# A change to a kernel

A Trainium2 kernel in Tile for eight cores. Each change is traced through the code before it is run; then its result is given, and at the end why.

## The inputs

From the reference program:

~~~python
kernel_name = 'mk_hybrid_d1_jaxref_r4_b17724'
~~~

The reference program's inputs, by name, type and shape, before any split over the cores:

~~~text
L0_attn_a_x: bfloat16 [4, 2048, 256]
L0_attn_a_Wq: bfloat16 [256, 256]
L0_attn_a_Wk: bfloat16 [256, 256]
L0_attn_a_Wv: bfloat16 [256, 256]
L0_attn_a_Wo: bfloat16 [256, 256]
L0_attn_b_Wq: bfloat16 [256, 256]
L0_attn_b_bq: bfloat16 [256]
L0_attn_b_Wk: bfloat16 [256, 256]
L0_attn_b_bk: bfloat16 [256]
L0_attn_b_Wv: bfloat16 [256, 256]
L0_attn_b_bv: bfloat16 [256]
L0_ffn_W_r: bfloat16 [256, 256]
L0_ffn_W_k: bfloat16 [256, 256]
L0_ffn_W_v: bfloat16 [256, 256]
L0_ffn_mu_r: bfloat16 [256]
L0_ffn_mu_k: bfloat16 [256]
~~~

## The kernel

This version passes the check below.

~~~python
import numpy as np
from contextlib import ExitStack
import concourse.bass as bass
import concourse.tile as tile
from concourse import mybir
from concourse.libnrt import CoreAddress
from concourse.replica_groups import get_dma_mask_from_physical, logical_to_physical_core_id
AF = mybir.ActivationFunctionType
ALU = mybir.AluOpType
AX = mybir.AxisListType
f32 = mybir.dt.float32
i32 = mybir.dt.int32
bf = mybir.dt.bfloat16
POOL = mybir.EngineType.Pool
D = 256
T = 2048
NB = 16
EPS = 1e-5
NEG = -30000.0
WARM = 384
def input_shard_spec():
    ab = ("core_a", "core_b")
    return {
        "L0_attn_a_x": (ab, None, None),
        "L0_attn_a_Wq": ("hbm", None),
        "L0_attn_a_Wk": ("hbm", None),
        "L0_attn_a_Wv": ("hbm", None),
        "L0_attn_a_Wo": (None, "hbm"),
    }
def _bf16(a):
    import ml_dtypes
    return np.asarray(a, dtype=ml_dtypes.bfloat16)
def _tables():
    pos = np.arange(T)
    rows = np.stack([np.ones(T), (pos // 8) * 8, pos % 8]).astype(np.float32)
    sel = np.zeros((8, 3, 2, 256), np.float32)
    for r in range(8):
        g = r & 1
        for i in range(8):
            slope = np.float64(2.0) ** (-8.0 * (8 * g + i + 1) / 16)
            slope = np.float64(np.float32(slope))
            parts = []
            rem = slope
            for _ in range(3):
                p = np.float64(_bf16(rem))
                parts.append(p)
                rem = rem - p
            c0 = (i // 4) * 128 + (i % 4) * 32
            for k, p in enumerate(parts):
                sel[r, 0, 0, c0 + 16 + 2 * k] = p
                sel[r, 0, 0, c0 + 17 + 2 * k] = p
                sel[r, 1, 0, c0 + 22 + 2 * k] = -1
                sel[r, 2, 0, c0 + 23 + 2 * k] = -1
                sel[r, 1, 1, c0 + 16 + 2 * k] = 1
                sel[r, 2, 1, c0 + 17 + 2 * k] = 1
                sel[r, 0, 1, c0 + 22 + 2 * k] = p
                sel[r, 0, 1, c0 + 23 + 2 * k] = p
            sel[r, 0, 1, c0 + 28] = 1
    csel = np.zeros((128, 3, 128), np.float32)
    csum = np.zeros((128, 32), np.float32)
    for j in range(4):
        for e, (c1, c2, c3) in enumerate([(-0.5, -2, 0), (-0.5, 0, 0), (-0.5, 2, 0), (0, 0, 0.125)]):
            csel[32 * j : 32 * j + 16, :, 32 * j + 28 + e] = [c1, c2, c3]
        csum[32 * j : 32 * j + 16, j] = 1
    p = np.arange(128)[:, None]
    j = np.arange(128)[None]
    diag = np.where(p > j, NEG, 0.0)
    jj = np.arange(256)[None]
    maskq = np.where((jj >= p) & (jj <= p + 128), 0.0, NEG)
    cc = np.concatenate([np.arange(64), np.arange(128, 192)])[None]
    keep = (cc >= p % 64) & (cc <= p % 64 + 128)
    tabs = np.concatenate([np.eye(128), diag, diag.T, csel.reshape(128, 384), np.where(keep, 0.0, NEG), keep, maskq, csum], axis=1)
    return rows, sel, tabs
def kernel(tc, ins, outs):
    nc = tc.nc
    with ExitStack() as es:
        const = es.enter_context(tc.sbuf_pool(name="const", bufs=1))
        _build(tc, nc, ins, outs[0], es, const)
def _build(tc, nc, ins, out, es, const):
    rows, sel, tabs = _tables()
    pid = nc.sync.partition_id()
    wk = es.enter_context(tc.sbuf_pool(name="wk", bufs=2))
    pp = es.enter_context(tc.sbuf_pool(name="pp", bufs=4))
    ps_s = es.enter_context(tc.psum_pool(name="ps_s", bufs=3))
    ps_m = es.enter_context(tc.psum_pool(name="ps_m", bufs=1))
    def mm(o, l, r, start=True, stop=True, **kw):
        return nc.tensor.matmul(o, l, r, start=start, stop=stop, skip_group_check=True, **kw)
    def ctile(shape, dt, name, tag=None):
        return const.tile(shape, dt, name=name, tag=tag or name)
    def chain(a, b):
        tc.add_manual_dep(a.ins, b.ins.name, mybir.DependencyInfo(
            mybir.DependencyClass.NoSync, mybir.DependencyReason.SCHED_ONLY), reason="concurrent row or column tiles")
    alt = [0, 0]
    fast = [0]
    keep_warm = [1]
    def misc(shape, dt, name):
        alt[1] += 1
        if alt[0] and alt[1] % 2:
            n = int(np.prod(shape[1:])) * (2 if dt == bf else 4)
            assert n <= 2048
            t = ps_s.tile([128, 4096 // (2 if dt == bf else 4)], dt, name=name + "s", tag="s")
            v = t[0 : shape[0], 0 : n // (2 if dt == bf else 4)]
            if len(shape) == 3:
                v = v.rearrange("p (a b) -> p a b", a=shape[1])
            elif len(shape) == 4:
                v = v.rearrange("p (a b c) -> p a b c", a=shape[1], b=shape[2])
            return v
        return ps_m.tile(shape, dt, name=name, tag="misc")
    V, S, G = nc.vector, nc.scalar, nc.gpsimd
    pend = []
    nxt = []
    def s_tile():
        return ps_s.tile([128, 2, 512], f32, name="s")
    def step(emit_s, emit_pv):
        first = nxt.pop() if nxt else s_tile()
        pend.append((emit_pv, emit_s(first, s_tile())))
        if len(pend) > 1:
            return drain(1)
    def run(steps):
        last = None
        for st in steps:
            last = step(*st) or last
        return last
    def heat(v):
        for j in range(4):
            mm(v[32 * j : 32 * j + 32, :], ident[:, 0:32], wsrc[:, 0 : v.shape[-1]], tile_position=(0, 32 * j))
    def warm():
        t = s_tile()
        heat(t[:, 0, 0:WARM])
        nxt.append(t)
    def drain(n=None):
        last = None
        for _ in range(len(pend) if n is None else n):
            f, st = pend.pop(0)
            last = f(st)
        return last
    x_in = ins["L0_attn_a_x"]
    xr = x_in[0].rearrange("(n p) d -> p n d", p=128)
    x_tm = ctile([128, NB, D], bf, "x_tm", "tA")
    wnat = ctile([128, 3, D], bf, "wnat")
    tabt = ctile([128, tabs.shape[1]], bf, "tabt")
    tabh = nc.inline_tensor(np.ascontiguousarray(_bf16(tabs)), name="tb_tabs")
    prow = ctile([3, T], bf, "prow", "tP")
    prh = nc.inline_tensor(_bf16(rows), name="tb_prow")
    selh = nc.inline_tensor(_bf16(sel.reshape(24, 512)), name="tb_sel")
    selt = ctile([3, 2, 256], bf, "selt")
    nc.sync.dma_start(out=x_tm[:, 0:2, :], in_=xr[:, 0:2, :])
    nc.scalar.dma_start(out=x_tm[:, 2:4, :], in_=xr[:, 2:4, :])
    nc.sync.dma_start(out=tabt[:], in_=tabh[:, :])
    for i, nm in enumerate(["Wq", "Wk", "Wv"]):
        [nc.sync, nc.scalar, nc.sync][i].dma_start(out=wnat[:, i, :], in_=ins["L0_attn_a_" + nm][:, :])
    nc.scalar.dma_start(out=prow[:], in_=prh[:, :])
    nc.sync.dma_start(out=selt[:].rearrange("a b c -> a (b c)"), in_=selh[bass.ds(pid * 3, 3), :])
    for i in range(1, 4):
        nc.scalar.dma_start(out=x_tm[:, 4 * i : 4 * i + 4, :], in_=xr[:, 4 * i : 4 * i + 4, :])
    ident = tabt[:, 0:128]
    mneg = tabt[:, 128:256]
    mnegT = tabt[:, 256:384]
    cselt = [tabt[:, 384 + 128 * i : 512 + 128 * i] for i in range(3)]
    maskt = tabt[:, 768:896].rearrange("p (c e) -> p c e", e=64)
    keept = tabt[:, 896:1024].rearrange("p (c e) -> p c e", e=64)
    maskq = tabt[:, 1024:1280]
    csum = tabt[:, 1280:1312]
    wsrc = ctile([128, 512], bf, "wsrc")
    V.memset(wsrc[:], 0.0)
    def rsqrt(var, n, y, tag):
        v = wk.tile([128, 8], f32, name="ve" + tag)
        u = wk.tile([128, 8], f32, name="u" + tag)
        h = wk.tile([128, 8], i32, name="h" + tag)
        v, u, h = v[:, 0:n], u[:, 0:n], h[:, 0:n]
        V.tensor_scalar(v, var, EPS, None, ALU.add)
        V.tensor_scalar(h, v.bitcast(i32), 1, None, ALU.arith_shift_right)
        V.tensor_scalar(y.bitcast(i32), h, -1.0, float(0x5F3759DF), ALU.mult, ALU.add)
        for _ in range(2):
            V.tensor_tensor(u, v, y, ALU.mult)
            V.scalar_tensor_tensor(u, u, -0.5, y, ALU.mult, ALU.mult)
            V.scalar_tensor_tensor(y, u, 1.5, y, ALU.add, ALU.mult)
    def stats(src, mv, tag):
        st = wk.tile([128, 6], f32, name="st" + tag, bufs=4)
        V.bn_stats(st[:], src)
        V.bn_aggr(mv, st[:])
    def ln_blocks(src, n, dst, tag):
        mv = wk.tile([128, 8, 2], f32, name="mv" + tag)
        rs = wk.tile([128, 8], f32, name="rs" + tag)
        for i in range(n):
            stats(src(i), mv[:, i, :], tag)
        rsqrt(mv[:, 0:n, 1], n, rs[:, 0:n], tag)
        for i in range(n):
            V.tensor_scalar(dst(i), src(i), mv[:, i, 0:1], rs[:, i : i + 1], ALU.subtract, ALU.mult)
    wTp = ctile([128, 2, 2, 256], bf, "wTp")
    wvT = ctile([128, 2, 128], bf, "wvT")
    V.memset(wTp[:], 0.0)
    for c in range(2):
        pt = misc([128, 3, 128], bf, "ptw")
        for i in range(3):
            nc.tensor.transpose(pt[:, i, :], wnat[:, i, c * 128 : (c + 1) * 128], ident)
        dq = wTp[:, c, 0, :].rearrange("p (h e) -> p h e", e=32)[:, :, 0:16]
        dk = wTp[:, c, 1, :].rearrange("p (h e) -> p h e", e=32)[:, :, 0:16]
        S.mul(dq, pt[:, 0, :].rearrange("p (h e) -> p h e", e=16), 0.25)
        S.copy(dk, pt[:, 1, :].rearrange("p (h e) -> p h e", e=16))
        S.copy(wvT[:, c, :], pt[:, 2, :])
    wod = ctile([128, 2, 128], bf, "wod")
    woT = ctile([128, D], bf, "woT")
    nc.scalar.dma_start(out=wod[:], in_=ins["L0_attn_a_Wo"][:, :].rearrange("(a p) d -> p a d", p=128))
    xnT = ctile([128, 2, T], bf, "xnT", "tX")
    QTb = ctile([128, 2, T], bf, "QTb", "tQ")
    QTa = ctile([128, 2, T], bf, "QTa", "tU")
    KTa = ctile([128, 2, T], bf, "KTa", "tW")
    Vaug = ctile([128, NB, 8, 32], bf, "Vaug", "tY")
    mpad = ctile([128, 2, 128], bf, "mpad")
    krun = ctile([1, 2, 4], f32, "krun")
    flags = ctile([1, 8], i32, "flags")
    V.memset(krun[:], 0.0)
    yl = [ctile([128, 2, 7, D], bf, "yl0"), ctile([128, 2, 4, D], bf, "yl1")]
    xl = [ctile([128, 7, D], bf, "xl0"), ctile([128, 4, D], bf, "xl1")]
    gath = tc.dram_tile([4, T, D], bf, name="gath")
    G.memset(mpad[:], 0.0)
    G.memset(Vaug[:, :, :, 16:32], 1.0)
    cc = es.enter_context(
        tc.collective(replica_groups=[list(range(8))], shared_outs=[yl[0][:], yl[1][:], gath[:, :, :]], sems=5))
    sem_y = cc.sems[0:2]
    sem_g = cc.sems[2:5]
    def send(arm, target, dst, src, sem):
        base = arm.logical - arm.logical % 8
        ph = logical_to_physical_core_id(base + target)
        pa = CoreAddress.from_physical(ph)
        mask = get_dma_mask_from_physical(arm.pa.phys, ph)
        cc.remote_dma(dst, src, remote_sem=sem, pid=pa.pnc, routing_id=pa.rid, dma_engine_mask=mask)
    def increments(arm, sender, target):
        base = arm.logical - arm.logical % 8
        a = logical_to_physical_core_id(base + sender)
        b = logical_to_physical_core_id(base + target)
        return bin(get_dma_mask_from_physical(a, b)).count("1")
    def max_steps(b, gr, pe_mask):
        w = 128 * (b + 1)
        bs = slice(128 * b, 128 * b + 128)
        col = mpad[:, gr, :].rearrange("p (h e) -> p h e", e=32)[:, :, 28:29]
        for pr in range(2):
            cp = col[:, 2 * pr : 2 * pr + 2, :]
            for k0 in range(0, w, 512):
                kw = min(512, w - k0)
                ts = s_tile()
                for jj in range(2):
                    j = 2 * pr + jj
                    r = slice(32 * j, 32 * j + 32)
                    mm(ts[:, jj, 0:kw], QTb[r, gr, bs], KTa[r, gr, k0 : k0 + kw], tile_position=(32 * j, 0))
                if k0 + kw == w and pe_mask:
                    for jj in range(2):
                        mm(ts[:, jj, kw - 128 : kw], ident, mnegT, start=False)
                elif k0 + kw == w:
                    V.tensor_tensor(ts[:, :, kw - 128 : kw], ts[:, :, kw - 128 : kw],
                                    mnegT.unsqueeze(1).to_broadcast([128, 2, 128]), ALU.add)
                if k0 == 0:
                    V.tensor_reduce(cp, ts[:, :, 0:kw], AX.X, ALU.max, negate=True)
                else:
                    m2 = wk.tile([128, 2, 1], bf, name="m2")
                    V.tensor_reduce(m2[:], ts[:, :, 0:kw], AX.X, ALU.max, negate=True)
                    V.tensor_tensor(cp, cp, m2[:], ALU.min)
            if pr == 0:
                yield
        pc = misc([128, 128], f32, "pcm")
        mm(pc[:], mpad[:, gr, :], ident)
        V.tensor_tensor(QTa[:, gr, bs], pc[:], QTb[:, gr, bs], ALU.add)
        yield
    def true_max(b, gr):
        for _ in max_steps(b, gr, False):
            pass
    def proj(t):
        sl = slice(512 * t, 512 * t + 512)
        xn = wk.tile([128, 4, D], bf, name="xn")
        ln_blocks(lambda i: x_tm[:, 4 * t + i, :], 4, lambda i: xn[:, i, :], "a")
        for c in range(2):
            pt = misc([128, 512], bf, "ptx")
            for i in range(4):
                nc.tensor.transpose(pt[:, i * 128 : (i + 1) * 128], xn[:, i, c * 128 : (c + 1) * 128], ident)
            (S.copy if t < 2 else V.tensor_copy)(xnT[:, c, sl], pt[:])
            yield
        for gr in range(2):
            gs = slice(128 * gr, 128 * gr + 128)
            pq = misc([128, 512], f32, "pq")
            for c in range(2):
                mm(pq[:], wTp[:, c, 0, gs], xnT[:, c, sl], start=c == 0, stop=False)
            mm(pq[:], selt[:, 0, gs], prow[:, sl], start=False)
            S.copy(QTb[:, gr, sl], pq[:])
            yield
            pk = misc([128, 512], f32, "pk")
            for c in range(2):
                mm(pk[:], wTp[:, c, 1, gs], xnT[:, c, sl], start=c == 0, stop=False)
            mm(pk[:], selt[:, 1, gs], prow[:, sl], start=False)
            S.copy(KTa[:, gr, sl], pk[:])
            yield
    def prep_wo():
        for gr in range(2):
            wop = misc([128, D], bf, "wop")
            nc.tensor.transpose(wop[:, 0:128], wod[:, gr, :], ident)
            V.tensor_copy(woT[:, 128 * gr : 128 * gr + 128], wop[:, 0:128])
            yield
    def proj_v(t):
        pv = misc([128, 4, 128], f32, "pv")
        for i in range(4):
            b = 4 * t + i
            for c in range(2):
                mm(pv[:, i, :], xnT[:, c, b * 128 : (b + 1) * 128], wvT[:, c, :], start=c == 0, stop=c == 1)
        S.copy(Vaug[:, 4 * t : 4 * t + 4, :, 0:16], pv[:].rearrange("p b (h e) -> p b h e", e=16))
        yield
    def stat_a(t):
        sl = slice(512 * t, 512 * t + 512)
        mx = wk.tile([128, 2], bf, name="mx")
        for gr in range(2):
            Ps = wk.tile([128, 3, 512], bf, name="P123")
            V.tensor_tensor(Ps[:, 2, :], KTa[:, gr, sl], KTa[:, gr, sl], ALU.mult)
            if t > 0:
                V.tensor_tensor(Ps[:, 1, :], QTb[:, gr, sl], QTb[:, gr, sl], ALU.mult)
                V.tensor_tensor(Ps[:, 0, :], QTb[:, gr, sl], KTa[:, gr, sl], ALU.mult)
            pc = misc([128, 512], f32, "pc")
            lst = [2] if t == 0 else [0, 1, 2]
            for i in lst:
                mm(pc[:], cselt[i], Ps[:, i, :], start=i == lst[0], stop=i == 2)
            if t > 0:
                V.tensor_tensor(QTa[:, gr, sl], pc[:], QTb[:, gr, sl], ALU.add)
            V.tensor_reduce(mx[:, gr : gr + 1], pc[:], AX.X, ALU.max)
            yield
        prw = misc([1, 2, 128], f32, "prw")
        for gr in range(2):
            mm(prw[:, gr, :], mx[:, gr : gr + 1], ident)
        def heads(e):
            return prw[:].rearrange("p g (j e) -> p g j e", e=32)[:, :, :, e]
        V.tensor_tensor(krun[:], krun[:], heads(31), ALU.max)
        if t > 0:
            fa = wk.tile([1, 2, 4], f32, name="fa")
            V.tensor_tensor(fa[:], krun[:], heads(29), ALU.add)
            V.scalar_tensor_tensor(fa[:], fa[:], 68.0 / 74.0, heads(30), ALU.mult, ALU.max)
            fm = wk.tile([1, 1], f32, name="fm")
            V.tensor_reduce(fm[:], fa[:].rearrange("p a b -> p (a b)"), AX.X, ALU.max)
            V.tensor_scalar(flags[:, t - 1 : t], fm[:], 68.0, None, ALU.is_gt)
        yield
    def seq(*gens):
        for g in gens:
            yield from g
    def pull(g, n=1000, until=None):
        for _ in range(n):
            v = next(g, "end")
            if isinstance(v, tuple) or v == "end" or (until and v == until):
                return v
    def drive(steps, g, per=1):
        for st in steps:
            run([st])
            pull(g, per)
    ENG = [mybir.EngineType.PE, mybir.EngineType.DVE]
    def guard_a(t):
        unsafe = nc.values_load(flags[0:1, t - 1 : t], engines=ENG, min_val=0, max_val=1)
        with tc.If(unsafe == 1):
            for gr in range(2):
                for b in range(4 * t, 4 * t + 4):
                    true_max(b, gr)
    atms = {}
    def attn_steps(t):
        atm = wk.tile([128, 4, 128], bf, name="atm")
        atms[t] = atm
        out_ = []
        for gr in range(2):
            accs = []
            for kb in range(4 * t + 4):
                out_.append(a_step(atm, accs, t, gr, kb))
        return out_
    ytms = {}
    def out_proj(t, atm):
        pt = ps_s.tile([128, 8, 128], bf, name="pat", tag="s")
        for b in range(4):
            nc.tensor.transpose(pt[:, b, :], atm[:, b, :], ident)
        aT = wk.tile([128, 4, 128], bf, name="aT")
        V.tensor_copy(aT[:], pt[:, 0:4, :])
        py = ps_s.tile([128, 4, D], f32, name="py", tag="s")
        for b in range(4):
            mm(py[:, b, :], aT[:, b, :], woT[:])
        ytm = wk.tile([128, 4, D], bf, name="ytm")
        ytms[t] = ytm
        V.tensor_copy(ytm[:, 0:2, :], py[:, 0:2, :])
        V.tensor_copy(ytm[:, 2:4, :], py[:, 2:4, :])
    def a_step(atm, accs, qt, gr, kb):
        off = max(0, kb - 4 * qt) * 128
        w = 512 - off
        q0 = qt * 512 + off
        def emit_s(*ts):
            m = None
            for j in (2, 3, 0, 1):
                r = slice(32 * j, 32 * j + 32)
                m0, m = m, mm(ts[j // 2][:, j % 2, 0:w], KTa[r, gr, kb * 128 : (kb + 1) * 128], QTa[r, gr, q0 : q0 + w],
                              tile_position=(32 * j, 0))
                if m0 is not None:
                    chain(m, m0)
            if kb >= 4 * qt:
                for j in range(4):
                    m0, m = m, mm(ts[j // 2][:, j % 2, 0:128], ident, mneg, start=False)
                    chain(m, m0)
            Ps = []
            for pr in range(2):
                P = pp.tile([128, 2, 512], bf, name="P")
                S.activation(P[:, :, 0:w], ts[pr][:, :, 0:w], AF.Exp)
                Ps.append(P)
            return Ps
        def emit_pv(Ps):
            if not accs:
                accs.append(ps_m.tile([128, 512], f32, name="acc", tag="acc"))
            acc = accs[0]
            last = None
            for j in (2, 3, 0, 1):
                m0, last = last, mm(acc[32 * j : 32 * j + 32, off:512], Vaug[:, kb, gr * 4 + j, :], Ps[j // 2][:, j % 2, 0:w],
                          start=kb == 0, stop=kb == 4 * qt + 3, tile_position=(0, 32 * j))
                if m0 is not None:
                    chain(last, m0)
            if kb == 4 * qt + 3:
                with tc.high_priority():
                    ot = wk.tile([128, 512], bf, name="ot")
                    V.tensor_copy(ot[:], acc[:])
                    pt = ps_m.tile([128, 4, 4, 32], bf, name="pto", tag="acc")
                    for b in range(4):
                        nc.tensor.transpose(pt[:, b, :, :], ot[:, b * 128 : (b + 1) * 128], ident)
                    rc = wk.tile([128, 4, 4, 1], f32, name="rc")
                    V.reciprocal(rc[:], pt[:, :, :, 16:17])
                    V.tensor_tensor(
                        atm[:, :, gr * 64 : gr * 64 + 64].rearrange("p b (h e) -> p b h e", e=16),
                        pt[:, :, :, 0:16], rc[:].to_broadcast([128, 4, 4, 16]), ALU.mult)
                    if gr == 1:
                        out_proj(qt, atm)
            elif kb < 4 * qt and keep_warm[0]:
                warm()
            return last
        return emit_s, emit_pv
    def exchange(ts_, wait_seg=None):
        for arm in tc.SwitchCoreId([POOL], n=128):
            r = arm.logical % 8
            g = r & 1
            for t in ts_:
                for tg in range(2):
                    for si, (f, n) in enumerate([(5 * tg, 7), (10 + 2 * tg, 4)]):
                        b0, b1 = max(4 * t, f), min(4 * t + 4, f + n)
                        if b0 < b1:
                            send(arm, r - g + tg, yl[si][:, g, b0 - f : b1 - f, :], ytms[t][:, b0 - 4 * t : b1 - 4 * t, :],
                                 sem_y[0 if t < 3 else 1])
            if wait_seg is not None:
                tot = 0
                for tt in (range(3) if wait_seg == 0 else [3]):
                    for f, n in [(5 * g, 7), (10 + 2 * g, 4)]:
                        if max(4 * tt, f) < min(4 * tt + 4, f + n):
                            tot += increments(arm, r - g, r) + increments(arm, r - g + 1, r)
                cc.wait_inc(sem_y[wait_seg], tot, acquire=[yl[0][:], yl[1][:]] if wait_seg == 0 else [yl[1][:]])
    W = {}
    def prep_weights():
        def load_w(name, eng):
            t = wk.tile([128, 2, D], bf, name="wld", tag="wld", bufs=4)
            eng.dma_start(out=t[:], in_=ins[name][:, :].rearrange("(a p) d -> p a d", p=128))
            return t
        def wT(t, dst_copy):
            for c in range(2):
                pt = misc([128, D], bf, "ptw2")
                for a in range(2):
                    nc.tensor.transpose(pt[:, a * 128 : (a + 1) * 128], t[:, a, c * 128 : (c + 1) * 128], ident)
                dst_copy(c, pt)
                yield
        mu = ctile([128, 2, 2], bf, "mu")
        for i, nm in enumerate(["mu_r", "mu_k"]):
            nc.sync.dma_start(out=mu[:, i, :], in_=ins["L0_ffn_" + nm][:].rearrange("(c p) -> p c", p=128))
        muf = ctile([128, 2, 2, 2], f32, "muf")
        V.tensor_copy(muf[:, :, :, 0], mu[:])
        V.tensor_scalar(muf[:, :, :, 1], mu[:], -1.0, 1.0, ALU.mult, ALU.add)
        for nm, sh in [("wr", [128, 2, 2, D]), ("wk", [128, 2, 2, D]), ("wvf", [128, 2, D]),
                       ("wb", [128, 2, 2, 512]), ("wbv", [128, 2, D]), ("brow", [1, 2, D]), ("bpad", [1, 2, 512]),
                       ("ones", [1, 128]), ("bvb", [128, D])]:
            W[nm] = ctile(sh, bf, "W" + nm)
        W["bcol"] = ctile([128, 2, 4], f32, "Wbcol")
        def scaled(dst, i):
            def f(c, pt):
                for s in range(2):
                    V.tensor_scalar(dst[:, c, s, :], pt[:], muf[:, i, c, s : s + 1], None, ALU.mult)
            return f
        yield from wT(load_w("L0_ffn_W_r", nc.sync), scaled(W["wr"], 0))
        yield from wT(load_w("L0_ffn_W_k", nc.sync), scaled(W["wk"], 1))
        yield from wT(load_w("L0_ffn_W_v", nc.sync), lambda c, pt: V.tensor_scalar(W["wvf"][:, c, :], pt[:], 0.5, None, ALU.mult))
        G.memset(W["wb"][:], 0.0)
        for i, nm in enumerate(["L0_attn_b_Wq", "L0_attn_b_Wk"]):
            t = load_w(nm, nc.sync)
            for c in range(2):
                d = W["wb"][:, i, c, :].rearrange("p (h e) -> p h e", e=32)[:, :, 0:16]
                V.tensor_scalar(d, t[:, c, :].rearrange("p (h e) -> p h e", e=16), 0.25 if i == 0 else 1.0, None, ALU.mult)
        nc.sync.dma_start(out=W["wbv"][:], in_=ins["L0_attn_b_Wv"][:, :].rearrange("(a p) d -> p a d", p=128))
        nc.sync.dma_start(out=W["bvb"][:], in_=ins["L0_attn_b_bv"][:].unsqueeze(0).to_broadcast([128, D]))
        for i, nm in enumerate(["bq", "bk"]):
            nc.sync.dma_start(out=W["brow"][:, i, :], in_=ins["L0_attn_b_" + nm][:].unsqueeze(0))
        bp = W["bpad"]
        G.memset(bp[:], 0.0)
        G.memset(W["ones"][:], 1.0)
        for i in range(2):
            V.tensor_scalar(bp[:, i, :].rearrange("p (h e) -> p h e", e=32)[:, :, 0:16],
                            W["brow"][:, i, :].rearrange("p (h e) -> p h e", e=16), 0.25 if i == 0 else 1.0, None, ALU.mult)
        G.memset(bp[:, 1, :].rearrange("p (h e) -> p h e", e=32)[:, :, 16:17], 1.0)
        pb = misc([128, 8], f32, "pb")
        for i in range(2):
            for hg in range(4):
                mm(pb[:, 4 * i + hg : 4 * i + hg + 1], bp[:, i, hg * 128 : hg * 128 + 128], W["ones"][:, 0:1])
        V.tensor_copy(W["bcol"][:].rearrange("p a b -> p (a b)"), pb[:])
        yield
    def load_xl():
        gs = pid % 2
        xf = x_in[0]
        nc.sync.dma_start(out=xl[0][:], in_=xf[bass.ds(gs * 640, 896), :].rearrange("(n p) d -> p n d", p=128))
        nc.sync.dma_start(out=xl[1][:], in_=xf[bass.ds(gs * 256 + 1280, 512), :].rearrange("(n p) d -> p n d", p=128))
    o_tm = {}
    sqp = ctile([128, 2], bf, "sqp")
    def guard_c(si, c_max):
        pfl = misc([1, 128], f32, "pfl")
        mm(pfl[:], sqp[:, si : si + 1], ident)
        fmc = wk.tile([1, 1], f32, name="fmc")
        V.tensor_reduce(fmc[:], pfl[:], AX.X, ALU.max)
        V.tensor_scalar(flags[:, 4 + si : 5 + si], fmc[:], 60.0 * 60.0, None, ALU.is_gt)
        unsafe = nc.values_load(flags[0:1, 4 + si : 5 + si], engines=ENG, min_val=0, max_val=1)
        with tc.If(unsafe == 1):
            c_max()
    def segment(si, nb, nq, o0, W):
        m = 7 if si == 0 else 4
        sx = str(si)
        x1 = ctile([128, m, D], bf, "x1" + sx, "tA" if si == 0 else "x1" + sx)
        n1 = ctile([128, m, D], bf, "n1" + sx)
        nT = ctile([128, 2, 1 + 128 * m], bf, "nT" + sx)
        kact = ctile([128, 2, 128 * m], bf, "kact" + sx, "tP" if si == 0 else "kact1")
        x2 = ctile([128, m, D], bf, "x2" + sx)
        ob = ctile([128, m, D], bf, "o_tm" + sx)
        o_tm[si] = ob
        if si == 0:
            Qb = ctile([128, 4, 896], bf, "Qb", "tQ")
            Kb = ctile([128, 4, 896], bf, "Kb")
            VL = ctile([128, 7, 16, 32], bf, "VL")
            VU = ctile([128, 7, 16, 32], bf, "VU")
            otb = ctile([128, 4, 768], bf, "otb")
        else:
            halves = []
            for tg in ["tU", "tW", "tY"]:
                t = ctile([128, 4096], bf, "seg1" + tg, tg)
                halves += [t[:, 0:2048], t[:, 2048:4096]]
            Qb, Kb, otb = [h.rearrange("p (a b) -> p a b", a=4) for h in (halves[0], halves[1], halves[5])]
            VL, VU = [h.rearrange("p (a b c) -> p a b c", a=4, b=16) for h in halves[2:4]]
        def pairs(n, f=0):
            return [(b, min(2, n - b)) for b in range(f, n, 2)]
        for ap, val in [(nT[:, :, 0:1], 0.0), (VL[0:64, 0:nb, :, 16:32], 1.0), (VU[64:128, 0:nb, :, 16:32], 1.0),
                        (VL[64:128, 0:nb, :, :], 0.0), (VU[0:64, 0:nb, :, :], 0.0)]:
            tc.keep_in_program_order(G.memset(ap, val))
        mvs = ctile([128, 3, m, 2], f32, "mvs" + sx)
        rss = ctile([128, 3, m], f32, "rss" + sx)
        def evac(dst, src):
            (S.copy if fast[0] else V.tensor_copy)(dst, src)
        def norm_T(k, src, b, n):
            for i in range(b, b + n):
                V.tensor_scalar(n1[:, i, :], src[:, i, :], mvs[:, k, i, 0:1], rss[:, k, i : i + 1], ALU.subtract, ALU.mult)
            pt = misc([128, 2, 256], bf, "ptn")
            for i in range(n):
                for c in range(2):
                    nc.tensor.transpose(pt[:, c, i * 128 : (i + 1) * 128], n1[:, b + i, c * 128 : (c + 1) * 128], ident)
            evac(nT[:, :, 1 + b * 128 : 1 + (b + n) * 128], pt[:, :, 0 : n * 128])
        def groups(n, f=0):
            ps = pairs(n, f)
            return [ps[0:2], ps[2:]] if len(ps) > 2 else [ps]
        def rs_group(k, g):
            f, l = g[0][0], g[-1][0] + g[-1][1]
            rsqrt(mvs[:, k, f:l, 1], l - f, rss[:, k, f:l], "g")
        def ffn_k(b, n):
            t0 = b * 128
            w = n * 128
            pk = misc([128, 2, 256], f32, "pkf")
            for o in range(2):
                k = 0
                for c in range(2):
                    for s in range(2):
                        mm(pk[:, o, 0:w], W["wk"][:, c, s, o * 128 : (o + 1) * 128], nT[:, c, 1 + t0 - s : 1 + t0 - s + w],
                           start=k == 0, stop=k == 3)
                        k += 1
            kr = wk.tile([128, 2, 256], bf, name="kr")
            if fast[0]:
                S.activation(kr[:, :, 0:w], pk[:, :, 0:w], AF.Relu)
            else:
                V.tensor_scalar(kr[:, :, 0:w], pk[:, :, 0:w], 0.0, None, ALU.max)
            V.tensor_tensor(kact[:, :, t0 : t0 + w], kr[:, :, 0:w], kr[:, :, 0:w], ALU.mult)
        def ffn_r(b, n):
            pr = misc([128, 2, D], f32, "prf")
            for i in range(n):
                k = 0
                for c in range(2):
                    for s in range(2):
                        c0 = 1 + (b + i) * 128 - s
                        mm(pr[:, i, :], nT[:, c, c0 : c0 + 128], W["wr"][:, c, s, :], start=k == 0, stop=k == 3)
                        k += 1
            sg = wk.tile([128, 2, D], bf, name="sg", bufs=4)
            with tc.high_priority():
                S.activation(sg[:, 0:n, :], pr[:, 0:n, :], AF.Tanh, scale=0.5)
            return sg
        def ffn_v(b, n, sg, src, dst):
            pv = misc([128, 2, D], f32, "pvf")
            for i in range(n):
                for c in range(2):
                    mm(pv[:, i, :], kact[:, c, (b + i) * 128 : (b + i + 1) * 128], W["wvf"][:, c, :], start=c == 0, stop=c == 1)
            u = wk.tile([128, 2, D], bf, name="uf")
            V.scalar_tensor_tensor(u[:, 0:n, :], sg[:, 0:n, :], 1.0, pv[:, 0:n, :], ALU.add, ALU.mult)
            V.tensor_tensor(dst, u[:, 0:n, :], src[:, b : b + n, :], ALU.add)
        gs_ = groups(nb)
        for g in gs_:
            for b, n in g:
                V.tensor_tensor(x1[:, b : b + n, :], yl[si][:, 0, b : b + n, :], yl[si][:, 1, b : b + n, :], ALU.add)
                V.tensor_tensor(x1[:, b : b + n, :], x1[:, b : b + n, :], xl[si][:, b : b + n, :], ALU.add)
                for i in range(b, b + n):
                    stats(x1[:, i, :], mvs[:, 0, i, :], "g")
                yield None
            rs_group(0, g)
        for g in gs_:
            for b, n in g:
                norm_T(0, x1, b, n)
                yield None
            sgs = []
            for b, n in g:
                ffn_k(b, n)
                yield None
                sgs.append(ffn_r(b, n))
                yield None
            for (b, n), sg in zip(g, sgs):
                ffn_v(b, n, sg, x1, x2[:, b : b + n, :])
                for i in range(b, b + n):
                    stats(x2[:, i, :], mvs[:, 1, i, :], "g")
                yield None
            rs_group(1, g)
        yield "proj"
        np_ = len(pairs(nb))
        sqm = ctile([128, 2, np_], f32, "sqm" + sx)
        for g in gs_:
            for b, n in g:
                norm_T(1, x2, b, n)
                yield None
            for b, n in g:
                w = n * 128
                t0 = 1 + b * 128
                for i, dstt in enumerate([Qb, Kb]):
                    if alt[0] and fast[0]:
                        parts = [(0, 4, ps_s.tile([128, 4, 256], f32, name="pqb", tag="s"))]
                    else:
                        parts = [(0, 2, misc([128, 2, 256], f32, "pqb")), (2, 4, misc([128, 2, 256], f32, "pqb"))]
                    for h0, h1, pq in parts:
                        for hg in range(h0, h1):
                            for c in range(2):
                                mm(pq[:, hg - h0, 0:w], W["wb"][:, i, c, hg * 128 : (hg + 1) * 128], nT[:, c, t0 : t0 + w],
                                   start=c == 0, stop=c == 1)
                        if i == 0 and fast[0]:
                            for hg in range(h0, h1):
                                S.activation(dstt[:, hg, b * 128 : b * 128 + w], pq[:, hg - h0, 0:w], AF.Identity,
                                             bias=W["bcol"][:, i, hg : hg + 1])
                        else:
                            V.tensor_tensor(dstt[:, h0:h1, b * 128 : b * 128 + w], pq[:, :, 0:w],
                                            W["bcol"][:, i, h0:h1].unsqueeze(2).to_broadcast([128, h1 - h0, w]), ALU.add)
                        yield None
                psq = misc([128, 2, 256], f32, "psq")
                for i, dstt in enumerate([Qb, Kb]):
                    sq = wk.tile([128, 4, 256], bf, name="sq")
                    V.tensor_tensor(sq[:, :, 0:w], dstt[:, :, b * 128 : b * 128 + w], dstt[:, :, b * 128 : b * 128 + w], ALU.mult)
                    for hg in range(4):
                        mm(psq[32 * hg : 32 * hg + 32, i, 0:w], csum, sq[:, hg, 0:w], tile_position=(0, 32 * hg))
                V.tensor_reduce(sqm[:, :, b // 2], psq[:, :, 0:w], AX.X, ALU.max)
                yield None
                pv = misc([128, 2, D], f32, "pvb")
                for i in range(n):
                    for c in range(2):
                        mm(pv[:, i, :], nT[:, c, t0 + i * 128 : t0 + (i + 1) * 128], W["wbv"][:, c, :], start=c == 0, stop=c == 1)
                pvr = pv[:, 0:n, :].rearrange("p b (h e) -> p b h e", e=16)
                for dst, r in ((VL, slice(0, 64)), (VU, slice(64, 128))):
                    V.tensor_tensor(dst[r, b : b + n, :, 0:16], pvr[r],
                                    W["bvb"][r].rearrange("p (h e) -> p h e", e=16).unsqueeze(1).to_broadcast([64, n, 16, 16]),
                                    ALU.add)
                yield None
        yield "guard"
        def norms():
            sqr = wk.tile([128, 2], f32, name="sqr")
            V.tensor_reduce(sqr[:], sqm[:], AX.X, ALU.max)
            V.tensor_tensor(sqp[:, si : si + 1], sqr[:, 0:1], sqr[:, 1:2], ALU.mult)
            yield None
        def c_true_max():
            for lb in range(nq):
                k0, k1 = max(lb * 128 - 64, 0), min(lb * 128 + 192, 128 * nb)
                f = k0 - (lb * 128 - 64)
                for hg in range(4):
                    ts = [s_tile(), s_tile()]
                    mp = wk.tile([128, 128], bf, name="mpc")
                    V.memset(mp[:], 0.0)
                    for j in range(4):
                        r = slice(32 * j, 32 * j + 32)
                        mm(ts[j // 2][:, j % 2, 0 : k1 - k0], Qb[r, hg, lb * 128 : lb * 128 + 128], Kb[r, hg, k0:k1],
                           tile_position=(32 * j, 0))
                    for pr in range(2):
                        V.tensor_tensor(ts[pr][:, :, 0 : k1 - k0], ts[pr][:, :, 0 : k1 - k0],
                                        maskq[:, f : f + k1 - k0].unsqueeze(1).to_broadcast([128, 2, k1 - k0]), ALU.add)
                        V.tensor_reduce(mp[:].rearrange("p (h e) -> p h e", e=32)[:, 2 * pr : 2 * pr + 2, 16:17],
                                        ts[pr][:, :, 0 : k1 - k0], AX.X, ALU.max, negate=True)
                    pc = ps_m.tile([128, 128], f32, name="pcc", tag="misc")
                    mm(pc[:], mp[:], ident)
                    V.tensor_tensor(Qb[:, hg, lb * 128 : lb * 128 + 128], pc[:], Qb[:, hg, lb * 128 : lb * 128 + 128], ALU.add)
        x3 = ctile([128, m, D], bf, "x3" + sx, "tA" if si == 0 else "x1" + sx)
        def c_step(accs, a0, a1, hg, b, n, premask):
            w = n * 192
            def emit_s(*ts):
                so = [ts[j // 2][:, j % 2, 0:w].rearrange("p (i c) -> p i c", c=192) for j in range(4)]
                ms = []
                if premask:
                    for j in range(4):
                        ms.append(mm(so[j].rearrange("p i (c e) -> p i c e", e=64)[:, :, 0::2, :], ident,
                                     maskt.unsqueeze(1).to_broadcast([128, n, 2, 64])))
                for kb in range(b, b + n):
                    for h in range(2):
                        k0 = 128 * kb + 64 * h
                        parts = [(0, 192, k0, k0 - 64)]
                        if h == 0 and kb == a0:
                            parts = [(64, 192, k0, k0), (0, 64, 128 * (a1 if a1 < nb else a0), 128 * a1 - 64)]
                        if h == 1 and kb == a1 - 1:
                            parts = [(0, 128, k0, k0 - 64), (128, 192, 128 * max(a0, 1) - 64, 128 * a0)]
                        for x, (c0, c1, kk, qq) in enumerate(parts):
                            for j in range(4):
                                r = slice(32 * j, 32 * j + 32)
                                ms.append(mm(so[j][64 * h : 64 * h + 64, kb - b, c0:c1], Kb[r, hg, kk : kk + 64],
                                             Qb[r, hg, qq : qq + c1 - c0], start=not premask and kb == b and x == 0,
                                             tile_position=(32 * j, 64 * h)))
                for m0, m1 in zip(ms, ms[1:]):
                    chain(m1, m0)
                Ps = []
                for pr in range(2):
                    P = pp.tile([128, 2, 512], bf, name="P")
                    Pf = P[:].rearrange("p a b -> p (a b)")[:, 0 : 2 * w]
                    S.activation(Pf.rearrange("p (a b) -> p a b", a=2), ts[pr][:, :, 0:w], AF.Exp)
                    if not premask:
                        Pm = Pf.rearrange("p (a c e) -> p a c e", c=3, e=64)[:, :, 0::2, :]
                        V.tensor_tensor(Pm, Pm, keept.unsqueeze(1).to_broadcast([128, 2 * n, 2, 64]), ALU.mult)
                    Ps.append(Pf.rearrange("p (a i c) -> p a i c", a=2, c=192))
                return Ps
            def emit_pv(Ps):
                if not accs:
                    accs.append(ps_m.tile([128, 512], f32, name="acc", tag="acc"))
                acc = accs[0]
                ms = []
                for kb in range(b, b + n):
                    first, end = kb == a0, kb == a1 - 1
                    q0 = (kb - a0) * 128
                    mms = [(VL, kb, 64 if first else 0, 192, q0 if first else q0 - 64),
                           (VU, kb, 0, 128 if end else 192, q0)]
                    if first and a1 < nb:
                        mms.append((VL, a1, 0, 64, 128 * (a1 - a0) - 64))
                    if end and a0 > 0:
                        mms.append((VU, a0 - 1, 128, 192, 0))
                    for x, (vt, vb, c0, c1, qs) in enumerate(mms):
                        for j in range(4):
                            ms.append(mm(acc[32 * j : 32 * j + 32, qs : qs + c1 - c0], vt[:, vb, hg * 4 + j, :],
                                         Ps[j // 2][:, j % 2, kb - b, c0:c1], start=first and x == 0, tile_position=(0, 32 * j)))
                for m0, m1 in zip(ms, ms[1:]):
                    chain(m1, m0)
                last = ms[-1]
                if b + n == a1:
                    (S.copy if hg % 2 else V.tensor_copy)(otb[:, hg, a0 * 128 : a1 * 128], acc[:, 0 : (a1 - a0) * 128])
                    if hg == 3:
                        for l in range(a0, a1):
                            c_out(l)
                return last
            return emit_s, emit_pv
        def c_out(lb):
            pt = misc([128, 4, 4, 32], bf, "ptc")
            for hg in range(4):
                nc.tensor.transpose(pt[:, hg, :, :], otb[:, hg, lb * 128 : (lb + 1) * 128], ident)
            rc = wk.tile([128, 4, 4, 1], f32, name="rcb")
            V.reciprocal(rc[:], pt[:, :, :, 16:17])
            y = wk.tile([128, 4, 4, 16], bf, name="yb")
            V.tensor_tensor(y[:], pt[:, :, :, 0:16], rc[:].to_broadcast([128, 4, 4, 16]), ALU.mult)
            V.tensor_tensor(x3[:, lb, :], y[:].rearrange("p a b c -> p (a b c)"), x2[:, lb, :], ALU.add)
            stats(x3[:, lb, :], mvs[:, 2, lb, :], "g")
        def c_steps(premask):
            out_ = []
            for a0 in range(0, nq, 4 if si == 0 else 2):
                a1 = min(a0 + (4 if si == 0 else 2), nq)
                for hg in range(4):
                    accs = []
                    for b in range(a0, a1, 2):
                        out_.append(c_step(accs, a0, a1, hg, b, min(2, a1 - b), premask))
            return out_
        yield c_steps, c_true_max, norms
        for g in groups(nq) if si == 0 else [[p] for p in pairs(nq)]:
            rs_group(2, g)
            for b, n in g:
                norm_T(2, x3, b, n)
                yield None
            sgs = []
            for b, n in g:
                f = max(b, o0)
                ffn_k(f, b + n - f)
                yield None
                sgs.append(ffn_r(f, b + n - f))
                yield None
            for (b, n), sg in zip(g, sgs):
                f = max(b, o0)
                ffn_v(f, b + n - f, sg, x3, ob[:, f : b + n, :])
                yield None
    def gather(part):
        si = min(part, 2) // 2
        for arm in tc.SwitchCoreId([POOL], n=128):
            r = arm.logical % 8
            g = r & 1
            l0, l1 = [[(0, 4), (1, 4)], [(4, 6), (4, 6)], [(1, 3), (1, 4)]][part][g]
            f = [5 * g, 10 + 2 * g][si]
            send(arm, 0, gath[r // 2, (f + l0) * 128 : (f + l1) * 128, :].rearrange("(n p) d -> p n d", p=128),
                 o_tm[si][:, l0:l1, :], sem_g[part])
            if r == 0:
                cc.wait_inc(sem_g[part], sum(increments(arm, s, 0) for s in range(8)), acquire=[gath[:, :, :]])
                for lo, hi in [[(0, 4), (6, 9)], [(4, 6), (9, 11)], [(11, 16)]][part]:
                    nc.gpsimd.dma_start(out=out[:, lo * 128 : hi * 128, :], in_=gath[:, lo * 128 : hi * 128, :])
    for _ in range(14):
        t = s_tile()
        mm(t[:, 0, :], wsrc[:, 0:128], wsrc[:])
    def exact(gr):
        for b in range(4):
            yield from max_steps(b, gr, True)
    alt[0] = 1
    pull(proj(0))
    pull(proj(1))
    pull(stat_a(0))
    pull(stat_a(1))
    pull(proj_v(0))
    pull(proj_v(1))
    guard_a(1)
    alt[0] = 0
    st = attn_steps(1)
    run(st[:1])
    ge = seq(exact(0), exact(1))
    g = seq(prep_wo(), proj(2), proj_v(2), stat_a(2))
    for k, c in enumerate(st[1:]):
        run([c])
        pull(ge, 1)
        if k % 2:
            pull(g, 1)
    pull(ge)
    st = attn_steps(0)
    run(st[:1])
    exchange([1])
    drive(st[1:-1], g)
    pull(g)
    guard_a(2)
    run(st[-1:])
    st = attn_steps(2)
    run(st[:1])
    exchange([0])
    load_xl()
    g = seq(proj(3), proj_v(3), stat_a(3), prep_weights())
    drive(st[1:-1], g)
    pull(g)
    keep_warm[0] = 1
    guard_a(3)
    run(st[-1:])
    st = attn_steps(3)
    run(st[:1])
    exchange([2], wait_seg=0)
    g0 = segment(0, 7, 6, 0, W)
    keep_warm[0] = 0
    alt[0] = 1
    pull(g0, 5)
    run(st[1:7])
    nm = None
    for k, a in enumerate(st[7:-1]):
        run([a])
        for _ in range(2):
            if nm is None:
                if pull(g0, 1, until="guard") == "guard":
                    c0, c0_max, norms0 = pull(g0)
                    nm = norms0()
            else:
                pull(nm, 1)
    if nm is None:
        pull(g0, until="guard")
        c0, c0_max, norms0 = pull(g0)
        nm = norms0()
    pull(nm)
    run(st[-1:])
    drain()
    exchange([3], wait_seg=1)
    guard_c(0, c0_max)
    fast[0] = 1
    g1 = segment(1, 4, 4, 1, W)
    steps = c0(True)
    run(steps[:3])
    pull(g1, 2)
    nm = None
    for k, c in enumerate(steps[3:-1]):
        run([c])
        for _ in range(4):
            if nm is None:
                if pull(g1, 1, until="guard") == "guard":
                    c1, c1_max, norms1 = pull(g1)
                    nm = norms1()
    if nm is None:
        pull(g1, until="guard")
        c1, c1_max, norms1 = pull(g1)
        nm = norms1()
    pull(nm)
    guard_c(1, c1_max)
    run(steps[-1:])
    c1 = c1(True)
    run(c1[:1])
    pull(g0, 3)
    for i, c in enumerate(c1[1:]):
        run([c])
        pull(g0, 2)
        if i == 4:
            gather(0)
        if i == 5:
            pull(g1, 1)
    drain()
    pull(g0)
    gather(1)
    pull(g1)
    gather(2)
~~~

## The check

Each version is built for the chip and then run in the instruction-level simulator with its race detector on. The run must end, and the outputs must be finite and agree with the reference within bounds. A version can fail by a data race, a semaphore race, a deadlock, NaN or inf, wrong values, a read of memory that it has not written, or a refusal by the build. The simulator fills memory that was never written with NaN and refuses most reads of bytes that still belong to an earlier tile. Tile gives a tile its slot at its first write; tiles of one tag take their slots in the order in which the code first writes them, while other ready work may be reordered; a deadlock over slots is found when the kernel is built.

## Change 1, to the kernel above

~~~diff
--- before.py
+++ after.py
@@ -17,7 +17,7 @@
 NB = 16
 EPS = 1e-5
 NEG = -30000.0
-WARM = 384
+WARM = 512
 def input_shard_spec():
     ab = ("core_a", "core_b")
     return {
@@ -423,7 +423,7 @@
                         pt[:, :, :, 0:16], rc[:].to_broadcast([128, 4, 4, 16]), ALU.mult)
                     if gr == 1:
                         out_proj(qt, atm)
-            elif kb < 4 * qt and keep_warm[0]:
+            if (kb < 4 * qt and keep_warm[0]) or (keep_warm[0] == 2 and (kb < 4 * qt + 1 or gr == 0)):
                 warm()
             return last
         return emit_s, emit_pv
@@ -825,6 +825,7 @@
     pull(proj_v(1))
     guard_a(1)
     alt[0] = 0
+    keep_warm[0] = 2
     st = attn_steps(1)
     run(st[:1])
     ge = seq(exact(0), exact(1))
@@ -842,6 +843,7 @@
     pull(g)
     guard_a(2)
     run(st[-1:])
+    keep_warm[0] = 1
     st = attn_steps(2)
     run(st[:1])
     exchange([0])
~~~

### Trace

1. The hunks.
 - `WARM = 384` becomes 512: the column count of `heat` in `t[:, 0, 0:WARM]`, touching one bank of a tile of tag "s" and `wsrc`.
 - `elif kb < 4 * qt and keep_warm[0]` becomes an `if` with a second arm for mode 2: more `warm()` calls, each taking a tag "s" slot and an entry of `nxt`.
 - `keep_warm[0] = 2` before `attn_steps(1)`.
 - `keep_warm[0] = 1` before `attn_steps(2)`.

2. Does 512 columns still fit? `s_tile` is [128, 2, 512] fp32, so `t[:, 0, 0:512]` is 2048 bytes, exactly one bank. `wsrc` is [128, 512] bf16, fully written by `V.memset(wsrc[:], 0.0)`. The slice `wsrc[:, 0 : v.shape[-1]]` is the whole tile. The Trainium skill's PSUM page allows 512 output columns per matmul. The four calls write partitions 32j..32j+31 as column tiles over the same full rows, and that page allows different column tiles in one bank on disjoint partitions. Legal, no growth in space.

3. When does the new condition fire? Mode 1: `kb < 4 * qt` only. The old `elif` followed `kb == 4 * qt + 3`, which is disjoint from it, so modes 0 and 1 are unchanged. Mode 2, qt=1: gr 0 fires for kb 0..7, gr 1 for kb 0..4. Mode 2, qt=0: gr 0 for kb 0..3, gr 1 for kb 0.

4. Can `nxt` hold two tiles, or one forgotten? `step` does `first = nxt.pop() if nxt else s_tile()`, emits S, appends, then drains one entry. Thus each step pops before its single drain can push, and the depth never exceeds 1.
 - First trip: st[0] of qt=1 drains nothing; st[1] drains st[0] and pushes; st[2] pops.
 - Middle: st[8] (gr 1, kb 0) pops the tile pushed by st[6]'s drain, then drains st[7] (gr 0, kb 7), which runs the `ot`/`pto` block and then pushes; st[9] pops.
 - Last: st[12] (gr 1, kb 4) is drained in st[13], popped by st[14]. st[15] finds `nxt` empty.

5. Does a held tile meet `out_proj`, which takes two tag "s" tiles? `out_proj` runs only for gr 1, kb 4qt+3. For qt=1 that is in st[0] of `attn_steps(0)`, with `nxt` empty by step 4, and kb=7, gr=1 fails both arms. For qt=0 it is drained by the first step of `attn_steps(2)`, after `keep_warm[0] = 1`; 3 < 0 is false. No added warm tile is outstanding there.

6. Does a held tile cross the `tc.If` of `guard_a(2)`, whose `true_max` takes s tiles? `drive(st[1:-1], g)` runs st[1]..st[6] of qt=0, draining st[0]..st[5]. The last push is st[4] (gr 1, kb 0), drained in st[5] and popped in st[6]; st[5] is gr 1, kb 1 and does not push. `nxt` is empty at the guard. `guard_a(1)` precedes mode 2.

7. Slot deadlock among three slots? After st[8] the order of first writes on tag "s" is: second tile of st[8], warm tile W, one tile of `ge`, second tile of st[9]. W is held until the Exp of st[9]. The two tiles of st[8] free after their Exp, which waits only on the S matmuls and on `pp` slots. `pp` has four, and the P tiles of st[7] are freed by its PV, already emitted. One freed slot serves `ge`'s tile, freed by its mask matmul and reduce; the other serves st[9]. The new case, gr 0 ending, adds acc to `ot` to `pto` to the next acc on tag "acc"; that chain needs PE and VectorE but no "s" slot. In qt=0 the pulled `g` uses `misc` with `alt[0] = 0`, so tag "misc", not "s". No cycle.

8. Do zeros or stale bits reach scores on diagonal tiles, now warmed first? For qt=1, kb=5: off=128, w=384. `heat` sets bits and zeros on columns 0..511 of the first bank. The S matmul for j=0 has start=True over 128 partitions; the PSUM page says it clears the bank's bits and overwrites its columns 0..383. The `mneg` matmul with start=False then adds on 0:128, where bits are set. Exp reads `0:w` only. Columns 384..511 are never read. Values are identical.

9. Ordering: `heat`, S and mask all run on TensorE in one tile, in program order by dependency; `heat` spans all rows, so it is no separate row tile beside S's row tile 0. Slot reuse after Exp is Tile's release. Closed.

10. Weighing: no fault found; no semaphore or DMA is touched. The riskiest new access is the warm tile pushed at gr 0, kb 4qt+3 and held while `exact` or `g` runs; `first = nxt.pop() if nxt else s_tile()` closes it in the next step, and `kb < 4 * qt + 1` for gr 1 leaves `nxt` empty before `out_proj` and the guard. The forecast is a pass.

Verdict before the run: it passes the check (chance of passing: 91 in 100).

### Result

The version passed the check.

## Why change 1 passed

A near version deadlocked:

~~~text
concourse.bass_interp.DeadlockException: Deadlock detected!
Tile s_1616 (needed by I-1615, BassTileConditionalBlock from kernel.py::352) is waiting for a slot of tag 's' (without tag= or offset=, a tile's tag is its name) of pool 'ps_s' (bufs=3); only 1 of that tag's slots is held (by s_1599), but this control-flow block can't start until as many are free as its body uses.
If the tiles on a line above must be live at the same time, raise bufs= for their tag or give some of them another tag.
Core 0, ins I-1913, InstMatmult from kernel.py::87 deadlocked waiting for instruction I-1903, InstMatmult from kernel.py::87 to start in instruction I-1913
[cut]
~~~

From that version to this one:

~~~diff
--- before.py
+++ after.py
@@ -424,5 +424,5 @@
                     if gr == 1:
                         out_proj(qt, atm)
-            if (kb < 4 * qt and keep_warm[0]) or (keep_warm[0] == 2 and (kb < 4 * qt + 3 or gr == 0)):
+            if (kb < 4 * qt and keep_warm[0]) or (keep_warm[0] == 2 and (kb < 4 * qt + 1 or gr == 0)):
                 warm()
             return last
~~~

The place closest to breaking is `guard_a(2)`. Its `tc.If` body runs `true_max`, which takes tag "s" tiles from a pool of three slots. The message states the rule: "this control-flow block can't start until as many are free as its body uses". A warm tile left in `nxt` across the guard keeps its slot until the step after the guard uses it.

Before that guard, `drive(st[1:-1], g)` runs st[1] to st[6] of `attn_steps(0)`, and st[6] drains st[5], which is gr 1, kb 1. Here `kb < 4 * qt + 1` gives 1 < 1, false, so nothing is pushed. The last push, for st[4] (kb 0), came in st[5] and was popped in st[6]. `nxt` is empty at the guard.

The near version has `kb < 4 * qt + 3`: 1 < 3 is true, so st[6] ends with a written warm tile whose next user, `run(st[-1:])`, comes after the guard. The message fits: a BassTileConditionalBlock wants `s_1616` while one slot is held by `s_1599`. Line 352, counted from the hunk headers, is the `with tc.If(unsafe == 1):` of `guard_a`. The message does not say which call, but `guard_a(2)` is the only one at which the two versions differ in what `nxt` holds, so `s_1599` is this warm tile. The body's slot count is not printed; with one of three slots held, it must exceed two.

On a chip. No chip run of this version is shown, and a pass in the simulator leaves that open.

The trace in hindsight. The forecast was right. Step 6 decided it: it counted the last push as st[4], popped in st[6], and found `nxt` empty at `guard_a(2)`. The near version's deadlock shows that exactly this count matters. Step 4's trips and step 5's check at `out_proj` recount correctly. The pass settles step 7's doubt about three slots while one warm tile is held beside the `ge` tile. Step 6 did not state that the block needs as many free slots as its body uses; it needed only the empty `nxt`.

To carry over. When a change makes a pipeline take pool tiles ahead of use, list which of them are still held at each `tc.If` whose body takes new tiles of the same tag, since the block starts only when as many of that tag's slots are free as those new tiles use.
